# LSTM residual kernel: prologue reworked (bias load and transpose, recurrent weight load and split, PSUM banks for the first projection)

A Trainium2 kernel in raw Bass, reviewed for correctness before it was run.

## The reference

~~~python
import numpy as np
import jax
import jax.numpy as jnp
def _softmax(x, axis=-1):
    return jax.nn.softmax(x, axis=axis)
def _gelu(x):
    return jax.nn.gelu(x, approximate=True)
def _silu(x):
    return jax.nn.silu(x)
def _sigmoid(x):
    return jax.nn.sigmoid(x)
def _layernorm(x, axis=-1, eps=1e-05):
    m = jnp.mean(x, axis=axis, keepdims=True)
    v = jnp.var(x, axis=axis, keepdims=True)
    return (x - m) / jnp.sqrt(v + eps)
def _scatter_add(tgt, idx, src, axis=0):
    return tgt.at[idx].add(src)
def _segment_sum(src, seg, n):
    return jax.ops.segment_sum(src, seg, n)
kernel_name = 'mk_cond_resid_d1_seqx_r4_355262'
def setup_inputs(seed: int=0):
    np.random.seed(seed)
    _w = jnp.asarray
    def _rec_inputs():
        import jax
        import jax.numpy as jnp
        _rk = jax.random.key(seed)
        x = -0.000125 + 0.9999 * jax.random.normal(jax.random.fold_in(_rk, 1), (8, 512, 256), jnp.float32)
        _lenS = 512 - jax.random.randint(jax.random.fold_in(_rk, 7), (8,), 0, max(1, 512 // 4) + 1, jnp.int32)
        _lenS2 = 512 - jax.random.randint(jax.random.fold_in(_rk, 8), (8,), 0, max(1, 512 // 4) + 1, jnp.int32)
        cond_1024 = -0.00493535 + 1.00056 * jax.random.normal(jax.random.fold_in(_rk, 11), (8, 256), jnp.float32)
        return (x, cond_1024)
    x, cond_1024 = _rec_inputs()
    def _L0_cond_setup():
        import jax, jax.numpy as jnp
        import numpy as np
        import math
        N, T, D, H = (64, 128, 256, 256)
        def lstm_forward(x, h0, Wx, Wh, b):
            Hd = h0.shape[1]
            xW = jnp.einsum('ntd,dg->ntg', x, Wx) + b
            c0 = jnp.zeros_like(h0)
            def step(carry, xw_t):
                prev_h, prev_c = carry
                a = xw_t + prev_h @ Wh
                i = jax.nn.sigmoid(a[:, :Hd])
                f = jax.nn.sigmoid(a[:, Hd:2 * Hd])
                o = jax.nn.sigmoid(a[:, 2 * Hd:3 * Hd])
                g = jnp.tanh(a[:, 3 * Hd:])
                next_c = f * prev_c + i * g
                next_h = o * jnp.tanh(next_c)
                return ((next_h, next_c), next_h)
            (_, _), hs = jax.lax.scan(step, (h0, c0), jnp.swapaxes(xW, 0, 1))
            return jnp.swapaxes(hs, 0, 1)
        key = jax.random.key(seed)
        k1, k2, k3, k4 = jax.random.split(key, 4)
        x = jax.random.normal(k1, (N, T, D), dtype=jnp.float32)
        h0 = jax.random.normal(k2, (N, H), dtype=jnp.float32)
        Wx = jax.random.normal(k3, (D, 4 * H), dtype=jnp.float32) / math.sqrt(D)
        Wh = jax.random.normal(k4, (H, 4 * H), dtype=jnp.float32) / math.sqrt(H)
        b = jnp.zeros((4 * H,), dtype=jnp.float32)
        return {'x': x, 'h0': h0, 'Wx': Wx, 'Wh': Wh, 'b': b}
    _L0_cond_all = _L0_cond_setup()
    _L0_cond_in = {k: v for k, v in _L0_cond_all.items() if k in ('Wx', 'Wh', 'b')}
    del _L0_cond_all
    return {'x': x, 'cond_1024': cond_1024, 'L0_cond_Wx': _L0_cond_in['Wx'], 'L0_cond_Wh': _L0_cond_in['Wh'], 'L0_cond_b': _L0_cond_in['b']}
def reference(x, cond_1024, L0_cond_Wx, L0_cond_Wh, L0_cond_b):
    import jax
    import jax.numpy as jnp
    def _L0_cond_ref(x, h0, Wx, Wh, b):
        import jax, jax.numpy as jnp
        import numpy as np
        import math
        N, T, D, H = (64, 128, 256, 256)
        def lstm_forward(x, h0, Wx, Wh, b):
            Hd = h0.shape[1]
            xW = jnp.einsum('ntd,dg->ntg', x, Wx) + b
            c0 = jnp.zeros_like(h0)
            def step(carry, xw_t):
                prev_h, prev_c = carry
                a = xw_t + prev_h @ Wh
                i = jax.nn.sigmoid(a[:, :Hd])
                f = jax.nn.sigmoid(a[:, Hd:2 * Hd])
                o = jax.nn.sigmoid(a[:, 2 * Hd:3 * Hd])
                g = jnp.tanh(a[:, 3 * Hd:])
                next_c = f * prev_c + i * g
                next_h = o * jnp.tanh(next_c)
                return ((next_h, next_c), next_h)
            (_, _), hs = jax.lax.scan(step, (h0, c0), jnp.swapaxes(xW, 0, 1))
            return jnp.swapaxes(hs, 0, 1)
        return lstm_forward(x, h0, Wx, Wh, b)
    x = x + _L0_cond_ref(x, cond_1024, L0_cond_Wx, L0_cond_Wh, L0_cond_b)
    return x
_drawn_inputs = setup_inputs
def setup_inputs(seed=0):
    import zlib
    import numpy as np
    out = dict(_drawn_inputs(seed))
    spreads = {'L0_cond_b': (0.0, 0.1)}
    factors = {}
    for name, (base, spread) in spreads.items():
        noise = np.random.default_rng([zlib.crc32(name.encode()), seed]).standard_normal(out[name].shape)
        drawn = base * np.exp(spread * noise) if base else spread * noise
        out[name] = jnp.asarray(drawn.astype(out[name].dtype))
    for name, factor in factors.items():
        out[name] = (out[name] * factor).astype(out[name].dtype)
    return out
~~~

## The kernel before

This version passed the check below.

~~~python
import concourse.bass as bass
from concourse import mybir
from contextlib import ExitStack
def lstm_residual(nc, x, h0, Wx, Wh, b, out):
    fp32 = mybir.dt.float32
    bf16 = mybir.dt.bfloat16
    ALU = mybir.AluOpType
    ACT = mybir.ActivationFunctionType
    AX = mybir.AxisListType
    N, T, D = x.shape
    HID = h0.shape[1]
    P = 128
    KD = D // P
    C = HID // P
    G = 4
    REF_GATE = [3, 1, 0, 2]
    PARTS = 3
    TS = 16
    COLS = TS * N
    HALVES = 2
    STEPS = TS * HALVES
    TURNS = T // STEPS
    GROUPS = T // TS
    TILES = C * G
    PIECES = 2
    PS = TS // PIECES
    FIRST = G - 1
    LOADS = FIRST * PARTS
    EARLY = 4
    ctx = ExitStack()
    with ctx:
        def sb(name, shape, dt=fp32):
            return ctx.enter_context(nc.sbuf_tensor(name, shape, dt))
        def ps(name, shape, dt=fp32):
            return ctx.enter_context(nc.psum_tensor(name, shape, dt))
        def sem(name):
            return ctx.enter_context(nc.semaphore(name))
        wx = sb("wx", [P, KD, G * HID])
        wh = sb("wh", [P, C, G * HID])
        wh_rest = sb("wh_rest", [P, C, G * HID])
        wh_part = [sb(f"wh_part{p}", [P, C, G * HID], bf16) for p in range(PARTS)]
        bias_raw = sb("bias_raw", [P, TILES])
        bias = sb("bias", [P, TILES])
        ident = sb("ident", [P, P])
        ident_bf = sb("ident_bf", [P, P], bf16)
        x_rows = [sb(f"x_rows{h}", [COLS, D]) for h in range(HALVES)]
        xT = [sb(f"xT{h}", [P, KD, COLS]) for h in range(HALVES)]
        XZ = [sb(f"XZ{h}", [P, PARTS * TILES * COLS]) for h in range(HALVES)]
        h0_rows = sb("h0_rows", [N, HID])
        H = [sb(f"H{h}", [P, C * PARTS * COLS]) for h in range(HALVES)]
        H0 = sb("H_init", [P, C * PARTS * N])
        halves = sb("halves", [P, C, PS * N])
        h_half = [sb(f"h_half{p}", [P, C, PS * N]) for p in range(PIECES)]
        yT = sb("yT", [P, C, COLS])
        y_rows = sb("y_rows", [COLS, D])
        X = [[sb(f"X{p}{c}", [P, 1 + G, N]) for c in range(C)] for p in range(2)]
        FI = [sb(f"FI{c}", [P, 2, N]) for c in range(C)]
        o_sum = [sb(f"o_sum{c}", [P, N]) for c in range(C)]
        Z = [[ps(f"Z{p}{c}", [P, 512]) for c in range(C)] for p in range(2)]
        ZO = [ps(f"ZO{c}", [P, 512]) for c in range(C)]
        XP = ps("XP", [P, 512])
        T_ps = ps("T_ps", [P, 512])
        ZCOLS = slice(0, PARTS * FIRST * N)
        SUMS = slice(ZCOLS.stop, ZCOLS.stop + FIRST * N)
        TANH_C = slice(SUMS.stop, SUMS.stop + N)
        OCOLS = slice(0, PARTS * N)
        wx_in = sem("wx_in")
        wh_in = sem("wh_in")
        bias_in = sem("bias_in")
        h0_in = sem("h0_in")
        x_in = [sem(f"x_in{h}") for h in range(HALVES)]
        consts_made = sem("consts_made")
        ident_bf_made = sem("ident_bf_made")
        bias_made = sem("bias_made")
        wh_split = sem("wh_split")
        h0_T = sem("h0_T")
        h0_copied = sem("h0_copied")
        H0_split = sem("H0_split")
        xT_made = sem("xT_made")
        xT_copied = sem("xT_copied")
        xp_made = sem("xp_made")
        xp_copied = sem("xp_copied")
        xz_rest = sem("xz_rest")
        z_done = [sem(f"z_done{c}") for c in range(C)]
        o_done = [sem(f"o_done{c}") for c in range(C)]
        o_summed = [sem(f"o_summed{c}") for c in range(C)]
        summed = [sem(f"summed{c}") for c in range(C)]
        gates_done = [sem(f"gates_done{c}") for c in range(C)]
        fi_done = [sem(f"fi_done{c}") for c in range(C)]
        S_done = [sem(f"S_done{c}") for c in range(C)]
        tanh_done = [sem(f"tanh_done{c}") for c in range(C)]
        H_done = [sem(f"H_done{c}") for c in range(C)]
        rest_done = [sem(f"rest_done{c}") for c in range(C)]
        state_done = [sem(f"state_done{c}") for c in range(C)]
        half_done = sem("half_done")
        yT_done = sem("yT_done")
        y_made = sem("y_made")
        y_copied = sem("y_copied")
        y_out = sem("y_out")
        H_val = [t[:, :].rearrange("q (c p t n) -> q c p t n", c=C, p=PARTS, t=TS) for t in H]
        H_up = [t[:, :].bitcast(bf16).rearrange("q (c p t n u) -> q c p t n u", c=C, p=PARTS, t=TS, u=2) for t in H]
        H0_val = H0[:, :].rearrange("q (p c n) -> q p c n", c=C, p=PARTS)
        H0_up = H0[:, :].bitcast(bf16).rearrange("q (p c n u) -> q p c n u", c=C, p=PARTS, u=2)
        XZ_val = [t[:, :].rearrange("q (p j t) -> q p j t", p=PARTS, j=TILES) for t in XZ]
        XZ_up = [t[:, :].bitcast(bf16).rearrange("q (p j t u) -> q p j t u", p=PARTS, j=TILES, u=2) for t in XZ]
        def gate_w(w, k, g, c):
            at = REF_GATE[g] * HID + c * P
            return w[:, k, at:at + P]
        PROJ = [(2, 2), (3, 4), (5, 6), (7, 8), (9, 10), (11, 12), (13, 13), (14, 14)]
        FILL = ((360,) * 4, (400,) * 3, (400,) * 2)
        FILL_AT = SUMS.stop + N
        block = ctx.enter_context(nc.Block())
        def turns(eng, body):
            body(0, True, False)
            with eng.Fori(1, TURNS - 1) as i:
                body(i, False, False)
            body(TURNS - 1, False, True)
        @block.sync
        def _(sp):
            def load_x(i, half):
                t0 = i * STEPS + half * TS
                src = x[:, bass.ds(t0, TS), :].rearrange("n t d -> t n d")
                sp.dma_start(x_rows[half][:, :], src).then_inc(x_in[half], 16)
            def store_y(t0):
                dst = out[:, bass.ds(t0, TS), :].rearrange("n t d -> t n d")
                sp.dma_start(dst, y_rows[:, :]).then_inc(y_out, 16)
            sp.dma_start(h0_rows[:, :], h0).then_inc(h0_in, 16)
            load_x(0, 0)
            sp.dma_start(wx[:, :, :], Wx.rearrange("(k p) n -> p k n", p=P)).then_inc(wx_in, 16)
            for g in range(G):
                for c in range(C):
                    at = REF_GATE[g] * HID + c * P
                    j = c * G + g
                    sp.dma_start(bias_raw[:, j:j + 1], b[at:at + P].rearrange("(p a) -> p a", a=1)).then_inc(bias_in, 16)
            load_x(0, 1)
            def body(i, first, last):
                for half in range(HALVES):
                    g = i * HALVES + half
                    if not last:
                        sp.wait_ge(xT_made, g + 1)
                        load_x(i + 1, half)
                    if not (first and half == 0):
                        sp.wait_ge(y_copied, g)
                        store_y(i * STEPS + half * TS - TS)
            turns(sp, body)
            sp.wait_ge(y_copied, GROUPS)
            store_y(T - TS)
            sp.wait_ge(y_out, 16 * GROUPS)
        @block.gpsimd
        def _(pool):
            nc.gpsimd.memset(ident[:, :], 0.0).then_inc(consts_made, 1)
            nc.gpsimd.memset(halves[:, :, :], 0.5).then_inc(consts_made, 1)
            pool.wait_ge(consts_made, 2)
            nc.gpsimd.affine_select(out=ident[:, :], in_=ident[:, :], compare_op=ALU.not_equal, fill=1.0, base=0,
                                    pattern=[[-1, P]], channel_multiplier=1).then_inc(consts_made, 1)
            def split_xz(g, half, j0, j1):
                lot = j0 // (j1 - j0)
                lots = TILES // (j1 - j0)
                pool.wait_ge(xp_copied, g * TILES + j1)
                for p in range(1, PARTS):
                    if p > 1:
                        pool.wait_ge(xz_rest, (g * lots + lot) * (PARTS - 1) + p - 1)
                    nc.gpsimd.tensor_tensor(XZ_val[half][:, p, j0:j1, :], XZ_val[half][:, p - 1, j0:j1, :],
                                            XZ_up[half][:, p - 1, j0:j1, :, 1], ALU.subtract).then_inc(xz_rest, 1)
            def residual(g, half, piece):
                done = g * TS + (piece + 1) * PS
                for c in range(C):
                    pool.wait_ge(H_done[c], done)
                if not (isinstance(g, int) and g == 0):
                    pool.wait_ge(y_made, g)
                pool.wait_ge(xT_copied, g + 1)
                s0, s1 = piece * PS, (piece + 1) * PS
                nc.gpsimd.tensor_tensor(h_half[piece][:, :, :], H_val[half][:, :, 0, s0:s1, :].rearrange("q c t n -> q c (t n)"),
                                        halves[:, :, :], ALU.mult).then_inc(half_done, 1)
                pool.wait_ge(half_done, g * PIECES + piece + 1)
                nc.gpsimd.tensor_tensor(yT[:, :, s0 * N:s1 * N], h_half[piece][:, :, :], xT[half][:, :, s0 * N:s1 * N],
                                        ALU.add).then_inc(yT_done, 1)
            for j in range(0, TILES, 2):
                split_xz(0, 0, j, j + 2)
            def body(i, first, last):
                for half in range(HALVES):
                    g = i * HALVES + half
                    more = not (last and half == 1)
                    if not (first and half == 0):
                        residual(g - 1, 1 - half, 1)
                    for j in range(0, TILES // 2, 2):
                        if more:
                            split_xz(g + 1, 1 - half, j, j + 2)
                    residual(g, half, 0)
                    for j in range(TILES // 2, TILES, 2):
                        if more:
                            split_xz(g + 1, 1 - half, j, j + 2)
            turns(pool, body)
            residual(GROUPS - 1, 1, 1)
        @block.scalar
        def _(act):
            act.dma_start(wh[:, :, :], Wh.rearrange("(k p) n -> p k n", p=P)).then_inc(wh_in, 16)
            def copy_xT(g, half):
                act.wait_ge(xT_made, g + 1)
                if not isinstance(g, int) or g >= 2:
                    act.wait_ge(yT_done, (g - 1) * PIECES)
                nc.scalar.activation(xT[half][:, :, :].rearrange("p k c -> p (k c)"), T_ps[:, 0:KD * COLS],
                                     ACT.Copy).then_inc(xT_copied, 1)
            def copy_xp(g, half, j):
                act.wait_ge(xp_made, g * TILES + j + 1)
                nc.scalar.activation(XZ_val[half][:, 0, j, :], XP[:, 0:COLS], ACT.Identity,
                                     bias=bias[:, j:j + 1], scale=1.0 if j % G == 0 else 0.5).then_inc(xp_copied, 1)
            def copy_y(g):
                act.wait_ge(y_made, g + 1)
                if not (isinstance(g, int) and g == 0):
                    act.wait_ge(y_out, 16 * g)
                nc.scalar.activation(y_rows[:, :], T_ps[:, 0:D], ACT.Copy).then_inc(y_copied, 1)
            act.wait_ge(h0_T, 1)
            nc.scalar.activation(H0[:, 0:C * N], T_ps[:, 0:C * N], ACT.Copy, scale=2.0).then_inc(h0_copied, 1)
            copy_xT(0, 0)
            act.wait_ge(bias_made, 2)
            for j in range(TILES):
                copy_xp(0, 0, j)
            def step(t, s):
                par = s % 2
                for c in range(C):
                    act.wait_ge(summed[c], t + 1)
                    nc.scalar.activation(X[par][c][:, 1:G, :].rearrange("q g n -> q (g n)"),
                                         Z[par][c][:, SUMS],
                                         ACT.Tanh).then_inc(gates_done[c], 1)
                for c in range(C):
                    act.wait_ge(o_summed[c], t + 1)
                    nc.scalar.activation(X[par][c][:, G, :], o_sum[c][:, :], ACT.Tanh)
                    act.wait_ge(S_done[c], t + 2)
                    nc.scalar.activation(Z[par][c][:, TANH_C], X[1 - par][c][:, 0, :], ACT.Tanh,
                                         scale=0.5).then_inc(tanh_done[c], 1)
            def body(i, first, last):
                for half in range(HALVES):
                    g = i * HALVES + half
                    more = not (last and half == 1)
                    for s in range(TS):
                        step(i * STEPS + half * TS + s, s)
                        if s == 0 and more:
                            copy_xT(g + 1, 1 - half)
                        if s == 2 and not (first and half == 0):
                            copy_y(g - 1)
                        for j in range(TILES):
                            if more and s == PROJ[j][KD - 1]:
                                copy_xp(g + 1, 1 - half, j)
            turns(act, body)
            copy_y(GROUPS - 1)
        @block.vector
        def _(dve):
            for c in range(C):
                nc.vector.memset(X[0][c][:, 0, :], 0.0).then_inc(S_done[c], 1)
            dve.wait_ge(consts_made, 3)
            nc.vector.tensor_copy(ident_bf[:, :], ident[:, :]).then_inc(ident_bf_made, 1)
            dve.wait_ge(bias_in, 16 * TILES)
            nc.vector.tensor_scalar(bias[:, :], bias_raw[:, :], 0.5, None, ALU.mult).then_inc(bias_made, 1)
            dve.wait_ge(bias_made, 1)
            nc.vector.tensor_copy(bias[:, 0:TILES:G], bias_raw[:, 0:TILES:G]).then_inc(bias_made, 1)
            dve.wait_ge(wh_in, 16)
            sig = slice(0, 3 * HID)
            tan = slice(3 * HID, 4 * HID)
            nc.vector.tensor_scalar(wh[:, :, sig], wh[:, :, sig], 0.25, None, ALU.mult).then_inc(wh_split, 1)
            nc.vector.tensor_scalar(wh[:, :, tan], wh[:, :, tan], 0.5, None, ALU.mult).then_inc(wh_split, 1)
            dve.wait_ge(wh_split, 2)
            nc.vector.tensor_copy(wh_part[0][:, :, :], wh[:, :, :]).then_inc(wh_split, 1)
            dve.wait_ge(wh_split, 3)
            nc.vector.tensor_tensor(wh_rest[:, :, :], wh[:, :, :], wh_part[0][:, :, :],
                                    ALU.subtract).then_inc(wh_split, 1)
            dve.wait_ge(wh_split, 4)
            nc.vector.tensor_copy(wh_part[1][:, :, :], wh_rest[:, :, :]).then_inc(wh_split, 1)
            dve.wait_ge(wh_split, 5)
            nc.vector.tensor_tensor(wh_part[2][:, :, :], wh_rest[:, :, :], wh_part[1][:, :, :],
                                    ALU.subtract).then_inc(wh_split, 1)
            dve.wait_ge(h0_copied, 1)
            for p in range(1, PARTS):
                if p > 1:
                    dve.wait_ge(H0_split, p - 1)
                nc.vector.tensor_tensor(H0_val[:, p, :, :], H0_val[:, p - 1, :, :], H0_up[:, p - 1, :, :, 1],
                                        ALU.subtract).then_inc(H0_split, 1)
            def add_parts(t, s, c):
                z = Z[s % 2][c]
                dve.wait_ge(z_done[c], t + 1)
                nc.vector.tensor_reduce(z[:, SUMS], z[:, ZCOLS].rearrange("q (p m) -> q m p", p=PARTS),
                                        axis=AX.X, op=ALU.add).then_inc(summed[c], 1)
            def add_o_parts(t, c):
                dve.wait_ge(o_done[c], t + 1)
                nc.vector.tensor_reduce(o_sum[c][:, :], ZO[c][:, OCOLS].rearrange("q (p m) -> q m p", p=PARTS),
                                        axis=AX.X, op=ALU.add).then_inc(o_summed[c], 1)
            def products(t, s, c):
                now = X[s % 2][c]
                dve.wait_ge(gates_done[c], t + 1)
                nc.vector.scalar_tensor_tensor(out=FI[c][:, :, :], in0=now[:, 2:4, :], scalar=1.0,
                                               in1=now[:, 0:2, :], op0=ALU.add, op1=ALU.mult).then_inc(fi_done[c], 1)
            def cell(t, s, c):
                dve.wait_ge(fi_done[c], t + 1)
                nc.vector.scalar_tensor_tensor(out=X[1 - s % 2][c][:, 0, :], in0=FI[c][:, 0, :], scalar=0.5,
                                               in1=FI[c][:, 1, :], op0=ALU.mult, op1=ALU.add).then_inc(S_done[c], 1)
            def state(t, half, s, c):
                dve.wait_ge(tanh_done[c], t + 1)
                nc.vector.scalar_tensor_tensor(out=H_val[half][:, c, 0, s, :], in0=X[s % 2][c][:, 4, :], scalar=1.0,
                                               in1=Z[s % 2][c][:, TANH_C], op0=ALU.add, op1=ALU.mult).then_inc(H_done[c], 1)
            def rest(t, half, s, c, p, before, after):
                dve.wait_ge(before, t + 1)
                nc.vector.tensor_tensor(H_val[half][:, c, p + 1, s, :], H_val[half][:, c, p, s, :],
                                        H_up[half][:, c, p, s, :, 1], ALU.subtract).then_inc(after, 1)
            def step(t, half, s):
                add_parts(t, s, 0)
                add_parts(t, s, 1)
                products(t, s, 0)
                add_o_parts(t, 0)
                cell(t, s, 0)
                products(t, s, 1)
                add_o_parts(t, 1)
                cell(t, s, 1)
                state(t, half, s, 0)
                rest(t, half, s, 0, 0, H_done[0], rest_done[0])
                state(t, half, s, 1)
                rest(t, half, s, 0, 1, rest_done[0], state_done[0])
                rest(t, half, s, 1, 0, H_done[1], rest_done[1])
                rest(t, half, s, 1, 1, rest_done[1], state_done[1])
            def body(i, first, last):
                for half in range(HALVES):
                    if not first:
                        dve.wait_ge(half_done, (i * HALVES + half - 1) * PIECES)
                    for s in range(TS):
                        step(i * STEPS + half * TS + s, half, s)
            turns(dve, body)
        @block.tensor
        def _(pe):
            def transpose_x(g, half, i):
                pe.wait_ge(x_in[half], 16 * (i + 1))
                if not (isinstance(g, int) and g == 0):
                    pe.wait_ge(xT_copied, g)
                    if not isinstance(g, int) or g > 2:
                        pe.wait_ge(y_copied, g - 2)
                for k in range(KD):
                    last = nc.tensor.transpose(T_ps[:, k * COLS:(k + 1) * COLS], x_rows[half][:, k * P:(k + 1) * P],
                                               ident[:, :])
                last.then_inc(xT_made, 1)
            def project(g, half, j, k):
                if j == 0 and k == 0:
                    pe.wait_ge(xT_copied, g + 1)
                if k == 0 and not (isinstance(g, int) and g == 0 and j == 0):
                    pe.wait_ge(xp_copied, g * TILES + j)
                mm = nc.tensor.matmul(XP[:, 0:COLS], gate_w(wx, k, j % G, j // G), xT[half][:, k, :],
                                      start=k == 0, stop=k == KD - 1)
                if k == KD - 1:
                    mm.then_inc(xp_made, 1)
            def transpose_y(g, with_x=True):
                pe.wait_ge(yT_done, (g + 1) * PIECES)
                if not (isinstance(g, int) and g == 0):
                    pe.wait_ge(y_copied, g)
                pe.wait_ge(xT_copied, g + 3 if with_x else GROUPS)
                for c in range(C):
                    last = nc.tensor.transpose(T_ps[:, c * P:(c + 1) * P], yT[:, c, :], ident[:, :])
                last.then_inc(y_made, 1)
            def fill(s, widths):
                for n, cols in enumerate(widths):
                    nc.tensor.matmul(Z[s % 2][n % C][:, FILL_AT:FILL_AT + cols], ident_bf[:, :],
                                     wh_part[0][:, 0, 0:cols], start=True, stop=True)
            def open_step(g, half, s):
                if s == 0:
                    pe.wait_ge(xz_rest, (g + 1) * (TILES // 2) * (PARTS - 1))
                for c in range(C):
                    nc.tensor.matmul(Z[s % 2][c][:, ZCOLS], ident_bf[:, :],
                                     XZ_up[half][:, :, c * G:c * G + FIRST, s * N:(s + 1) * N, 1],
                                     start=True, stop=False, skip_group_check=True)
            def open_o(t, half, s, any_before):
                for c in range(C):
                    if any_before:
                        pe.wait_ge(o_summed[c], t)
                    nc.tensor.matmul(ZO[c][:, OCOLS], ident_bf[:, :],
                                     XZ_up[half][:, :, c * G + FIRST, s * N:(s + 1) * N, 1],
                                     start=True, stop=False, skip_group_check=True)
            def recur(s, k, c, first, end, moving, last_k):
                z = Z[s % 2][c][:, ZCOLS].rearrange("q (p g n) -> q p g n", p=PARTS, g=FIRST)
                for n in range(first, end):
                    g, part = divmod(n, PARTS)
                    mm = nc.tensor.matmul(z[:, :, g, :], gate_w(wh_part[part], k, g, c), moving, start=False,
                                          stop=last_k, skip_group_check=True)
                if last_k:
                    mm.then_inc(z_done[c], 1)
            def recur_o(c, moving):
                z = ZO[c][:, OCOLS].rearrange("q (p n) -> q p n", p=PARTS)
                for k in range(C):
                    for part in wh_part:
                        mm = nc.tensor.matmul(z, gate_w(part, k, FIRST, c), moving[k], start=False,
                                              stop=k == C - 1, skip_group_check=True)
                mm.then_inc(o_done[c], 1)
            pe.wait_ge(consts_made, 3)
            pe.wait_ge(h0_in, 16)
            for c in range(C):
                mm = nc.tensor.transpose(T_ps[:, c * N:(c + 1) * N], h0_rows[:, c * P:(c + 1) * P], ident[0:N, 0:N])
            mm.then_inc(h0_T, 1)
            pe.wait_ge(h0_copied, 1)
            transpose_x(0, 0, 0)
            pe.wait_ge(wx_in, 16)
            for j in range(TILES):
                for k in range(KD):
                    project(0, 0, j, k)
            pe.wait_ge(ident_bf_made, 1)
            open_step(0, 0, 0)
            open_o(0, 0, 0, False)
            pe.wait_ge(wh_split, 6)
            def body(i, first, last):
                for half in range(HALVES):
                    g = i * HALVES + half
                    more = not (last and half == 1)
                    for s in range(TS):
                        t = i * STEPS + half * TS + s
                        start = first and half == 0 and s == 0
                        if start:
                            moving = [H0_up[:, :, k, :, 1] for k in range(C)]
                        elif s == 0:
                            moving = [H_up[1 - half][:, k, :, TS - 1, :, 1] for k in range(C)]
                        else:
                            moving = [H_up[half][:, k, :, s - 1, :, 1] for k in range(C)]
                        if start:
                            pe.wait_ge(H0_split, PARTS - 1)
                        else:
                            pe.wait_ge(state_done[0], t)
                        recur(s, 0, 0, 0, LOADS, moving[0], False)
                        recur(s, 0, 1, 0, EARLY, moving[0], False)
                        if not start:
                            pe.wait_ge(state_done[1], t)
                        recur(s, 1, 0, 0, LOADS, moving[1], True)
                        recur(s, 0, 1, EARLY, LOADS, moving[0], False)
                        recur(s, 1, 1, 0, LOADS, moving[1], True)
                        for c in range(C):
                            recur_o(c, moving)
                        if s < TS - 1 or more:
                            fill(s + 1, FILL[sum(steps.count(s) for steps in PROJ)])
                        if s < TS - 1:
                            open_step(g, half, s + 1)
                        elif more:
                            open_step(g + 1, 1 - half, 0)
                        if s == 0 and more:
                            transpose_x(g + 1, 1 - half, i + half)
                        if s == 1 and not (first and half == 0):
                            transpose_y(g - 1, more)
                        for j in range(TILES):
                            for k in range(KD):
                                if more and s == PROJ[j][k]:
                                    project(g + 1, 1 - half, j, k)
                        if s < TS - 1:
                            open_o(t + 1, half, s + 1, True)
                        elif more:
                            open_o(t + 1, 1 - half, 0, True)
            turns(pe, body)
            transpose_y(GROUPS - 1, False)
_INS = ["x", "cond_1024", "L0_cond_Wx", "L0_cond_Wh", "L0_cond_b"]
_OUT = ((8, 512, 256), "float32")
def kernel(**inputs):
    import numpy as _np
    import concourse.bacc as _bacc
    from concourse import mybir as _mybir
    from concourse.bass_utils import run_bass_kernel_spmd as _run
    nc = _bacc.Bacc("TRN2", target_bir_lowering=False, num_devices=1)
    arrays, args = {}, []
    for name in _INS:
        a = _np.ascontiguousarray(inputs[name])
        arrays[f"in_{name}"] = a
        args.append(nc.dram_tensor(f"in_{name}", a.shape, _mybir.dt.from_np(a.dtype), kind="ExternalInput").ap())
    args.append(nc.dram_tensor("out_0", _OUT[0], _mybir.dt.from_np(_np.dtype(_OUT[1])), kind="ExternalOutput").ap())
    lstm_residual(nc, *args)
    r = _run(nc, [arrays], core_ids=[0])
    return r.results[0]["out_0"]
~~~

## The change

The change shortens the work before the first LSTM step. The bias arrives in one contiguous DMA as eight rows and is transposed on TensorE instead of being gathered by eight column DMAs. The recurrent weights arrive in two halves, and their three-way bf16 split is shared between ScalarE, which scales and casts, and VectorE, which forms the remainders. The first group's input projection rotates over three PSUM banks (`XP` and both `ZO`), so TensorE no longer waits for each copy-out.

~~~diff
--- before.py
+++ after.py
@@ -38,9 +38,9 @@
         wx = sb("wx", [P, KD, G * HID])
         wh = sb("wh", [P, C, G * HID])
         wh_rest = sb("wh_rest", [P, C, G * HID])
         wh_part = [sb(f"wh_part{p}", [P, C, G * HID], bf16) for p in range(PARTS)]
-        bias_raw = sb("bias_raw", [P, TILES])
+        bias_rows = sb("bias_rows", [TILES, P])
         bias = sb("bias", [P, TILES])
         ident = sb("ident", [P, P])
         ident_bf = sb("ident_bf", [P, P], bf16)
         x_rows = [sb(f"x_rows{h}", [COLS, D]) for h in range(HALVES)]
@@ -59,20 +59,24 @@
         Z = [[ps(f"Z{p}{c}", [P, 512]) for c in range(C)] for p in range(2)]
         ZO = [ps(f"ZO{c}", [P, 512]) for c in range(C)]
         XP = ps("XP", [P, 512])
         T_ps = ps("T_ps", [P, 512])
+        PROJ0_BANKS = [XP] + ZO
         ZCOLS = slice(0, PARTS * FIRST * N)
+        WH_FACTORS = [(slice(0, 3 * HID), 0.25), (slice(3 * HID, 4 * HID), 0.5)]
         SUMS = slice(ZCOLS.stop, ZCOLS.stop + FIRST * N)
         TANH_C = slice(SUMS.stop, SUMS.stop + N)
         OCOLS = slice(0, PARTS * N)
         wx_in = sem("wx_in")
-        wh_in = sem("wh_in")
+        wh_in = [sem(f"wh_in{k}") for k in range(C)]
         bias_in = sem("bias_in")
         h0_in = sem("h0_in")
         x_in = [sem(f"x_in{h}") for h in range(HALVES)]
         consts_made = sem("consts_made")
         ident_bf_made = sem("ident_bf_made")
+        bias_T = sem("bias_T")
         bias_made = sem("bias_made")
+        wh_cast = sem("wh_cast")
         wh_split = sem("wh_split")
         h0_T = sem("h0_T")
         h0_copied = sem("h0_copied")
         H0_split = sem("H0_split")
@@ -125,14 +129,12 @@
                 dst = out[:, bass.ds(t0, TS), :].rearrange("n t d -> t n d")
                 sp.dma_start(dst, y_rows[:, :]).then_inc(y_out, 16)
             sp.dma_start(h0_rows[:, :], h0).then_inc(h0_in, 16)
             load_x(0, 0)
+            sp.dma_start(bias_rows[:, :], b.rearrange("(j p) -> j p", p=P)).then_inc(bias_in, 16)
             sp.dma_start(wx[:, :, :], Wx.rearrange("(k p) n -> p k n", p=P)).then_inc(wx_in, 16)
-            for g in range(G):
-                for c in range(C):
-                    at = REF_GATE[g] * HID + c * P
-                    j = c * G + g
-                    sp.dma_start(bias_raw[:, j:j + 1], b[at:at + P].rearrange("(p a) -> p a", a=1)).then_inc(bias_in, 16)
+            for k in range(C):
+                sp.dma_start(wh[:, k, :], Wh[k * P:(k + 1) * P, :]).then_inc(wh_in[k], 16)
             load_x(0, 1)
             def body(i, first, last):
                 for half in range(HALVES):
                     g = i * HALVES + half
@@ -193,30 +195,47 @@
             turns(pool, body)
             residual(GROUPS - 1, 1, 1)
         @block.scalar
         def _(act):
-            act.dma_start(wh[:, :, :], Wh.rearrange("(k p) n -> p k n", p=P)).then_inc(wh_in, 16)
             def copy_xT(g, half):
                 act.wait_ge(xT_made, g + 1)
                 if not isinstance(g, int) or g >= 2:
                     act.wait_ge(yT_done, (g - 1) * PIECES)
                 nc.scalar.activation(xT[half][:, :, :].rearrange("p k c -> p (k c)"), T_ps[:, 0:KD * COLS],
                                      ACT.Copy).then_inc(xT_copied, 1)
             def copy_xp(g, half, j):
                 act.wait_ge(xp_made, g * TILES + j + 1)
-                nc.scalar.activation(XZ_val[half][:, 0, j, :], XP[:, 0:COLS], ACT.Identity,
+                bank = PROJ0_BANKS[j % len(PROJ0_BANKS)] if isinstance(g, int) and g == 0 else XP
+                nc.scalar.activation(XZ_val[half][:, 0, j, :], bank[:, 0:COLS], ACT.Identity,
                                      bias=bias[:, j:j + 1], scale=1.0 if j % G == 0 else 0.5).then_inc(xp_copied, 1)
             def copy_y(g):
                 act.wait_ge(y_made, g + 1)
                 if not (isinstance(g, int) and g == 0):
                     act.wait_ge(y_out, 16 * g)
                 nc.scalar.activation(y_rows[:, :], T_ps[:, 0:D], ACT.Copy).then_inc(y_copied, 1)
             act.wait_ge(h0_T, 1)
+            act.wait_ge(bias_T, 1)
             nc.scalar.activation(H0[:, 0:C * N], T_ps[:, 0:C * N], ACT.Copy, scale=2.0).then_inc(h0_copied, 1)
+            for g in range(G):
+                at = C * N + REF_GATE[g] * C
+                nc.scalar.activation(bias[:, g:TILES:G], T_ps[:, at:at + C], ACT.Copy,
+                                     scale=1.0 if g == 0 else 0.5).then_inc(bias_made, 1)
             copy_xT(0, 0)
-            act.wait_ge(bias_made, 2)
+            act.wait_ge(bias_made, G)
+            def cast_first(k):
+                act.wait_ge(wh_in[k], 16)
+                for cols, factor in WH_FACTORS:
+                    nc.scalar.activation(wh_part[0][:, k, cols], wh[:, k, cols], ACT.Copy,
+                                         scale=factor).then_inc(wh_cast, 1)
+            def cast_second(k):
+                act.wait_ge(wh_split, 2 * (k + 1))
+                nc.scalar.activation(wh_part[1][:, k, :], wh_rest[:, k, :], ACT.Copy).then_inc(wh_cast, 1)
             for j in range(TILES):
                 copy_xp(0, 0, j)
+                if j in (2, 4):
+                    cast_first(j // 2 - 1)
+                if j in (5, 7):
+                    cast_second((j - 5) // 2)
             def step(t, s):
                 par = s % 2
                 for c in range(C):
                     act.wait_ge(summed[c], t + 1)
@@ -249,27 +268,18 @@
             for c in range(C):
                 nc.vector.memset(X[0][c][:, 0, :], 0.0).then_inc(S_done[c], 1)
             dve.wait_ge(consts_made, 3)
             nc.vector.tensor_copy(ident_bf[:, :], ident[:, :]).then_inc(ident_bf_made, 1)
-            dve.wait_ge(bias_in, 16 * TILES)
-            nc.vector.tensor_scalar(bias[:, :], bias_raw[:, :], 0.5, None, ALU.mult).then_inc(bias_made, 1)
-            dve.wait_ge(bias_made, 1)
-            nc.vector.tensor_copy(bias[:, 0:TILES:G], bias_raw[:, 0:TILES:G]).then_inc(bias_made, 1)
-            dve.wait_ge(wh_in, 16)
-            sig = slice(0, 3 * HID)
-            tan = slice(3 * HID, 4 * HID)
-            nc.vector.tensor_scalar(wh[:, :, sig], wh[:, :, sig], 0.25, None, ALU.mult).then_inc(wh_split, 1)
-            nc.vector.tensor_scalar(wh[:, :, tan], wh[:, :, tan], 0.5, None, ALU.mult).then_inc(wh_split, 1)
-            dve.wait_ge(wh_split, 2)
-            nc.vector.tensor_copy(wh_part[0][:, :, :], wh[:, :, :]).then_inc(wh_split, 1)
-            dve.wait_ge(wh_split, 3)
-            nc.vector.tensor_tensor(wh_rest[:, :, :], wh[:, :, :], wh_part[0][:, :, :],
-                                    ALU.subtract).then_inc(wh_split, 1)
-            dve.wait_ge(wh_split, 4)
-            nc.vector.tensor_copy(wh_part[1][:, :, :], wh_rest[:, :, :]).then_inc(wh_split, 1)
-            dve.wait_ge(wh_split, 5)
-            nc.vector.tensor_tensor(wh_part[2][:, :, :], wh_rest[:, :, :], wh_part[1][:, :, :],
-                                    ALU.subtract).then_inc(wh_split, 1)
+            for k in range(C):
+                for n, (cols, factor) in enumerate(WH_FACTORS):
+                    dve.wait_ge(wh_cast, 2 * k + n + 1)
+                    nc.vector.scalar_tensor_tensor(out=wh_rest[:, k, cols], in0=wh[:, k, cols], scalar=factor,
+                                                   in1=wh_part[0][:, k, cols], op0=ALU.mult,
+                                                   op1=ALU.subtract).then_inc(wh_split, 1)
+            for k in range(C):
+                dve.wait_ge(wh_cast, 2 * C + k + 1)
+                nc.vector.tensor_tensor(wh_part[2][:, k, :], wh_rest[:, k, :], wh_part[1][:, k, :],
+                                        ALU.subtract).then_inc(wh_split, 1)
             dve.wait_ge(h0_copied, 1)
             for p in range(1, PARTS):
                 if p > 1:
                     dve.wait_ge(H0_split, p - 1)
@@ -337,11 +347,14 @@
                 last.then_inc(xT_made, 1)
             def project(g, half, j, k):
                 if j == 0 and k == 0:
                     pe.wait_ge(xT_copied, g + 1)
-                if k == 0 and not (isinstance(g, int) and g == 0 and j == 0):
+                if k == 0 and not (isinstance(g, int) and g == 0):
                     pe.wait_ge(xp_copied, g * TILES + j)
-                mm = nc.tensor.matmul(XP[:, 0:COLS], gate_w(wx, k, j % G, j // G), xT[half][:, k, :],
+                elif k == 0 and j >= len(PROJ0_BANKS):
+                    pe.wait_ge(xp_copied, j + 1 - len(PROJ0_BANKS))
+                bank = PROJ0_BANKS[j % len(PROJ0_BANKS)] if isinstance(g, int) and g == 0 else XP
+                mm = nc.tensor.matmul(bank[:, 0:COLS], gate_w(wx, k, j % G, j // G), xT[half][:, k, :],
                                       start=k == 0, stop=k == KD - 1)
                 if k == KD - 1:
                     mm.then_inc(xp_made, 1)
             def transpose_y(g, with_x=True):
@@ -389,18 +402,21 @@
             pe.wait_ge(h0_in, 16)
             for c in range(C):
                 mm = nc.tensor.transpose(T_ps[:, c * N:(c + 1) * N], h0_rows[:, c * P:(c + 1) * P], ident[0:N, 0:N])
             mm.then_inc(h0_T, 1)
-            pe.wait_ge(h0_copied, 1)
+            pe.wait_ge(bias_in, 16)
+            nc.tensor.transpose(T_ps[:, C * N:C * N + TILES], bias_rows[:, :], ident[0:TILES, 0:TILES])\
+              .then_inc(bias_T, 1)
+            pe.wait_ge(bias_made, G)
             transpose_x(0, 0, 0)
             pe.wait_ge(wx_in, 16)
             for j in range(TILES):
                 for k in range(KD):
                     project(0, 0, j, k)
             pe.wait_ge(ident_bf_made, 1)
             open_step(0, 0, 0)
             open_o(0, 0, 0, False)
-            pe.wait_ge(wh_split, 6)
+            pe.wait_ge(wh_split, 3 * C)
             def body(i, first, last):
                 for half in range(HALVES):
                     g = i * HALVES + half
                     more = not (last and half == 1)
~~~

## The check

The check is the build for the chip, then a run in the instruction-level simulator with its race detector on. The run must end, and the outputs must be finite and agree with the reference within bounds. The ways it can end:

A. it passes
B. a data race: two accesses to the same memory (SBUF, PSUM or DRAM) that nothing orders, a PSUM bank conflict among them
C. a semaphore race: a wait that different increments can meet, or an increment or clear that is not ordered with a wait and can change what the wait sees
D. deadlock or hang: instructions wait on each other for ever, whether the build finds the cycle, the simulator stops, or the run times out
E. NaN or inf turns up in an output or on the way
F. wrong values: finite, but they differ from the reference by more than the check allows
G. a read of memory that was never written or still holds another tile's data, or an access out of bounds
H. the build refuses the kernel: no space, an operand or instruction that the hardware rules do not allow, or a check of the builder such as low-precision accumulation
I. the chip stops the program with an error

## The review, before the run

Only the prologue changes. The risks are the borrowed `ZO` banks, the reuse of `T_ps`, and the ACT/DVE handshake over the weights.

**Projection banks.** Tile j uses `PROJ0_BANKS[j % 3]` in both `project` and `copy_xp`, under the same test `isinstance(g, int) and g == 0`. In the body the callers pass g + 1, which is at least 1, so they stay on `XP`. For j >= 3, PE waits `xp_copied >= j + 1 - 3`. Tile 3 needs 1 (copy 0 done) and tile 7 needs 5 (copy 4 done, same bank `ZO[0]`). Each wait covers the copy that last read the bank. While ACT reads tile j, PE can reach only tiles j+1 and j+2, which are in other banks.

**Handing `ZO` back.** This is the place that deserves the least trust, because `open_o(0, 0, 0, False)` has no wait of its own. The last ACT reads are tile 5 (`ZO[1]`) and tile 7 (`ZO[0]`). `open_step(0, 0, 0)` comes first on PE and waits `xz_rest >= 8`. The pool's last lot waits `xp_copied >= 8` before it produces increments 7 and 8. All eight copies therefore precede the write. `open_o` starts with `start=True`, so the old projection values and written-bits do not leak into the 24 columns. Each projection group is closed with `stop` at k = 1.

**`T_ps`.** h0 fills columns 0–15 and the bias fills 16–23. ACT waits both `h0_T` and `bias_T` before reading, so PE does not write the bank during ACT's read. PE now waits `bias_made >= 4` rather than `h0_copied`. The H0 copy precedes the four bias copies on ACT. The passing version already relies on ACT finishing in order: the `X[par][c][:, G, :]` activation has no increment and is covered by the later `tanh_done`.

**Bias layout.** Row `REF_GATE[g]*2 + c` lands in column 16 + `REF_GATE[g]*2` + c. The slice `bias[:, g:TILES:G]` is columns g and g+4, which are tiles (c=0, g) and (c=1, g). The four copies fill all eight columns. The scale is 1.0 for g = 0 and 0.5 otherwise, as before. The transpose has the same shapes as the h0 one (8 x 128 with an 8 x 8 identity). ACT waits `bias_made >= 4` before using the bias as a pointer operand.

**Weight split counts.** ACT's order is `cast_first(0)` after tile 2, `cast_first(1)` after 4, `cast_second(0)` after 5 and `cast_second(1)` after 7. `wh_cast` therefore counts 1–2, 3–4, 5, 6. DVE waits 1, 2, 3, 4 and then 5, 6, which match in order. DVE's `wh_split` counts four remainders and then two third parts. ACT waits 2 and 4, and PE waits `3 * C` = 6. Each semaphore has one incrementing engine.

**Weight data ordering.** DVE reads the DMA-written `wh` through ACT's wait on `wh_in[k]` and then `wh_cast`. DVE's own read of `wh_rest` is ordered through ACT's `cast_second`. PE's read of ACT-written `wh_part[0]` and `wh_part[1]` is ordered through `wh_split`. Ordering through a third engine is already used for `XZ`.

**Deadlock.** All prologue DMAs issue on SP before any wait. ACT's `wh_split` waits need only earlier casts. PE's projections need only earlier ACT copies. DVE's later loop needs `cast_second`, which depends on its first loop. No cycle was found.

**Numerics.** The factors 0.25 and 0.5 are exact. `wh*factor - part0` equals the old remainder, so the rounding used in ACT's cast is compensated by the later parts. No other code read the in-place scaled `wh`.

**Build rules.** `scalar_tensor_tensor` mixes fp32 and bf16 inputs, as the old `tensor_tensor` did, and both start at partition 0. `Copy` with a scale was already used for H0. PSUM still has eight banks, and the new SBUF tile is small. No reference to `bias_raw` or to the single `wh_in` remains.

A 93%, B 2%, C 1%, D 1%, E 0.5%, F 1%, G 0.5%, H 1%, I 0%.

Forecast: A

## The result

The version passed the check.

## An earlier try

An earlier version of this change failed with a data race:

~~~text
PsumBankConflict: PSUM bank conflict (core 0): PE WRITE(T_ps) and the earlier Activation READ(T_ps) both use PSUM bank 7, partitions 0-31, and nothing orders them: the earlier instruction is Activation instruction #1 and engine PE is only synchronized with Activation instructions through #0. Two engines may not access one 2048-byte PSUM bank within the same 32-partition quadrant at the same time, reads included and whether or not their bytes overlap (here partitions 0-127 on Activation and 0-127 on PE): the bank is one single-ported RAM per partition and the hardware does not arbitrate. On trn2 the NEFF runs to completion and NRT reports TRAINIUM_NC_ERROR_TYPE_PSUM_COLLISION (NRT_EXEC_COMPLETED_WITH_ERR, code 1004), a colliding read can return corrupted data and a colliding Activation or DVE write is mostly dropped; measured for every pairing of a PE write, an Activation read or write and a DVE read or write in one block, clean across quadrants and across banks. Order the two with a semaphore wait, or put them on different banks. (neuron-cc's scheduler fences such pairs, in a pass concourse does not run; Tile serializes the accesses to each PSUM bank.)
[cut]
~~~

From that version to this one:

~~~diff
--- before.py
+++ after.py
@@ -213,8 +213,8 @@
                     act.wait_ge(y_out, 16 * g)
                 nc.scalar.activation(y_rows[:, :], T_ps[:, 0:D], ACT.Copy).then_inc(y_copied, 1)
             act.wait_ge(h0_T, 1)
+            act.wait_ge(bias_T, 1)
             nc.scalar.activation(H0[:, 0:C * N], T_ps[:, 0:C * N], ACT.Copy, scale=2.0).then_inc(h0_copied, 1)
-            act.wait_ge(bias_T, 1)
             for g in range(G):
                 at = C * N + REF_GATE[g] * C
                 nc.scalar.activation(bias[:, g:TILES:G], T_ps[:, at:at + C], ACT.Copy,
~~~

## Which parts matter

Each of these was run through the same check:

- the change without its part at lines 206 to 219 (from `nc.scalar.activation(XZ_val[half][:, 0, j, :], XP[:, 0:COLS], ACT.Iden`) of the kernel before: failed with a data race ("PsumBankConflict: PSUM bank conflict (core 0): PE WRITE(T_ps) and the earlier Activation READ(T_ps) both use PSUM bank 7, partitions 0-31, and nothing orders them: the earlier instruction is Activation instruction #1 and engine PE is only synchronized with Activation instructions through #0. Two engines may not access one 2048-byte PSUM bank within the same 32-partition quadrant at the same time, reads included and whether or not their bytes overlap (here partitions 0-127 on Activation and 0-127 on PE): the bank is one single-ported RAM per partition and")

## Why

In the version that passed, the check found no fault at any place below. The two failing runs decide only the first one. The rest is read from the code and agrees with the pass.

**Bank 7, `T_ps`.** On PE the code order is the two h0 transposes with `h0_T`, then `pe.wait_ge(bias_in, 16)`, then the bias transpose with `bias_T`. PE does not wait for `h0_copied` between the h0 writes and the bias write.

The order comes from the reader. ACT executes `act.wait_ge(h0_T, 1)` and `act.wait_ge(bias_T, 1)` before its first read of the bank, so both PE writes are finished before ACT reads.

The earlier try had the same lines with `act.wait_ge(bias_T, 1)` below the H0 copy. Moving that one line is the whole difference, and that try failed with "PE WRITE(T_ps) and the earlier Activation READ(T_ps) both use PSUM bank 7". The read must be the H0 copy, since the bias copies wait for `bias_T` and `copy_xT` waits for `xT_made`. The H0 copy reads columns 0–15 and the transpose writes 16–23. The bytes are disjoint, but the bank is the same.

The run without the part at lines 206 to 219 has no `bias_T` wait on ACT and fails with the same conflict. That part also holds the bank choice in `copy_xp`, the bias copies and the casts, so this run alone does not single out the wait. The earlier try does.

**Return of the bank.** `transpose_x(0, 0, 0)` overwrites `T_ps` after `pe.wait_ge(bias_made, G)`. The fourth bias copy is ACT's last read before that, and the H0 copy precedes it in ACT's order. Waiting for `h0_copied` here would leave the bias copies unordered with the write (not run).

The bias transpose also leaves the h0 data alone. The Trainium skill's page "PSUM — Partial Sum Buffer" says that a first matmul clears written-bits over the bank and not data.

**Projection banks.** Both sides pick `PROJ0_BANKS[j % len(PROJ0_BANKS)]` under the same test on g. For j = 3 to 7, PE waits `xp_copied` at j − 2. Tile 3 needs copy 0 and tile 7 needs copy 4, the last reader of the same bank in each case. A wait one lower would let PE write a bank that ACT may still be reading (not run).

**`ZO` handed back.** `open_o(0, 0, 0, False)` has no wait. It follows `open_step(0, 0, 0)`, which waits for `xz_rest` at 1 × 4 × 2 = 8. Increments 7 and 8 come from the pool's last lot, which waits for `xp_copied` at 8. Swapping the two calls would remove that order (not run).

**Weight split.** ACT raises `wh_cast` to 2, 4, 5 and 6. DVE waits for 1, 2, 3, 4 and then 5 and 6. DVE raises `wh_split` by four remainders and two third parts. ACT waits for 2 and 4, and PE waits for `3 * C` = 6. The cycle is open because each `cast_second` needs only remainders of earlier `cast_first` calls.

**Numbers.** Both uses of `wh` apply the same entry of `WH_FACTORS`, 0.25 or 0.5. The remainder therefore belongs to the scaled weight. Leaving the factor out on VectorE's side would give wrong weights (not run). The bias row order `REF_GATE[g] * C + c` matches the column slice `g:TILES:G`.

The evidence does not isolate the `ZO` handover, the three-bank rotation or the split. It also does not say how much time the new prologue saves.

## On a chip

No chip run is shown. Reuse of `T_ps` after `bias_made` relies on ACT finishing the H0 copy before the bias copies; the Trainium skill's page "TensorE: Matmul & The Clock Gate" calls ScalarE's queue strict FIFO, which supports it. The rounding of ACT's bf16 cast on silicon is not shown, but the code forms the remainder from whatever `wh_part[0]` holds.

## The review in hindsight

The forecast of A was right. The step that decided it is in the `T_ps` paragraph: "ACT waits both `h0_T` and `bias_T` before reading, so PE does not write the bank during ACT's read." That is exactly the line whose position separates the passing version from the earlier try. The review treated the bank as the unit of conflict, although columns 0–15 and 16–23 do not overlap.

The review also closed the `ZO` handover properly, by counting `xz_rest` to 8 and from there back to `xp_copied` at 8.

The ranking is a judgement that the runs do not settle. The review named the `ZO` handover, which is ordered as it said, as the place that deserves the least trust. Both failing runs shown are at `T_ps`, where the writer has no wait for `h0_copied` before the bias transpose and the order of that write depends on a single wait on the reader. The review noted the new PE wait for `bias_made` but did not say what a `bias_T` wait placed after the H0 copy would have done.

## What to carry to other kernels

When a second output is packed into a PSUM bank that already holds one, check the order of the accesses by bank and quadrant, not by columns: check that either the reader waits for both writes before its first read, or the second write waits for the first read and the next read waits for the second write. If the two writes come from different engines, check that they are ordered with each other too. When a change removes a writer's wait, look for the line on the other engine that now gives the order, and check where it stands relative to the first access. One wait a line too late was enough for a bank conflict in the run above.
